# A change to a kernel

A Trainium2 kernel in Tile. Each change is traced through the code before it is run; then its result is given, and at the end why.

## The inputs

From the reference program:

~~~python
kernel_name = 'mk_recurrent_d2_jaxref_r8_3048f7'
~~~

The reference program's inputs, by name, type and shape:

~~~text
L0_attn_x: float32 [16, 512, 128]
L0_attn_w_in: float32 [256, 128]
L0_attn_b_in: float32 [256]
L0_attn_w_a: float32 [128, 1, 32]
L0_attn_b_a: float32 [128]
L0_attn_w_b: float32 [128, 1, 32]
L0_attn_b_b: float32 [128]
L0_attn_w_out: float32 [128, 256]
L0_attn_b_out: float32 [128]
L0_ffn_wqkv: float32 [2, 128, 1536]
L0_ffn_q_scale: float32 [2, 64]
L0_ffn_k_scale: float32 [2, 64]
L0_ffn_wo: float32 [2, 512, 128]
L0_ffn_ln_g: float32 [2, 128]
L0_ffn_ln_b: float32 [2, 128]
L0_ffn_w1: float32 [2, 128, 682]
L0_ffn_b1: float32 [2, 682]
L0_ffn_w2: float32 [2, 341, 128]
L0_ffn_b2: float32 [2, 128]
L1_attn_Wq: float32 [128, 128]
L1_attn_bq: float32 [128]
L1_attn_Wk: float32 [128, 128]
L1_attn_bk: float32 [128]
L1_attn_Wv: float32 [128, 128]
L1_attn_bv: float32 [128]
L1_attn_Wo: float32 [128, 128]
L1_attn_bo: float32 [128]
L1_ffn_gamma_x: float32 [128]
L1_ffn_gamma_slot: float32 [128]
L1_ffn_slot_embeds: float32 [8, 64, 128]
L1_ffn_w1: float32 [128, 512]
L1_ffn_w2: float32 [512, 128]
~~~

## The kernel

This version passes the check below. Parts that the changes do not touch are left out, as marked.

~~~python
from contextlib import ExitStack
import numpy as np
import concourse.bass as bass
import concourse.tile as tile
from concourse import mybir
from concourse.masks import make_identity
F32 = mybir.dt.float32
F32R = mybir.dt.float32r
AF = mybir.ActivationFunctionType
ALU = mybir.AluOpType
AX = mybir.AxisListType
PSUM = bass.MemoryType.PSUM
DRAM = bass.MemoryType.DRAM
T = 512
D = 128
NW = 6
WS = 96
HID = 341
CH = [(0, 128), (128, 128), (256, 85)]
BIG = 1.0e30
ISQ8 = 1.0 / float(np.sqrt(8.0))
SQ128 = float(np.sqrt(128.0))
NBUF = {
    "s0": 2, "q0": 4, "B0": 2, "hT0": 2, "wq0": 2, "rt0": 2, "kT0": 2, "qT0": 2, "y0": 2, "lg0": 1, "wc0": 1, "o0": 1, "pt0": 1, "xi0": 3,
    "sa": 4, "qka": 2, "QSc": 3, "KSc": 3, "mmc": 1,
    "sd": 5, "ond": 1,
    "sb": 2, "Db": 1, "gmb": 2, "xrb": 2, "xTb": 1, "slb": 1, "prb": 1,
}
NPSUM = {"pq": 1, "sc": 1, "x": 1, "y": 1, "a": 1, "s1": 1, "s2": 1, "pv": 1}
TAGS = {"pq0": "pq", "pq1": "pq", "sc0": "sc", "sc1": "sc", "tr0": "x", "tr1": "y", "aA": "a", "aS1": "a", "aS2": "a", "aM": "a", "s1": "s1", "s2": "s2", "pv": "pv"}
TAIL = {
    ("aA", 2): ["tr0"], ("aA", 1): ["tr0"], ("aM", 2): ["tr1"], ("aM", 1): ["tr1"],
    ("s1", 1): ["s1", "pq0"], ("s2", 1): ["s2", "sc0"], ("s2", 2): ["s2", "sc0"],
}
TLS = True
CONV = 1.8
CONV0 = -0.2
TOT = {"C": 204.0, "P": 11.0, "L0": 93.0, "A": 24.0, "S1": 57.0, "S2": 52.6, "M": 33.0}
PLAN = [['L0', 0.0, 0.98], ['L0b', 1.4137, 0.98], ['A', 2.6025, 0.5], ['S1', 3.27875, 0.9696], ['S2', 3.8427842671143075, 0.98], ['M', 3.2785282551938075, 0.95]]
def tables():
# ... lines 41 to 46 left out
    power = (t - f(T // 2)) / f(32.0)
    sc = base[None, :] ** power[:, None]
    cos, sin = np.cos(fr), np.sin(fr)
    rot = np.stack(
        [
            np.concatenate([cos * sc, cos * sc], 1),
            np.concatenate([-sin * sc, sin * sc], 1),
            np.concatenate([cos / sc, cos / sc], 1),
            np.concatenate([-sin / sc, sin / sc], 1),
        ]
    ).astype(f)
# ... lines 58 to 77 left out
    for p in range(2):
        mask[:64, p] = m0 if p == 0 else m
        mask[64:, p] = m
    rot = np.ascontiguousarray(rot.reshape(4, 4, 128, 64).transpose(2, 0, 1, 3)).reshape(128, 1024)
    return rot, rope, mask.reshape(128, 256), col
def bc_row(ap, parts):
    return ap.rearrange("(o d) -> o d", o=1).to_broadcast([parts, ap.shape[0]])
def body(ctx, tc, a):
    nc = tc.nc
    NB = a["x"].shape[0]
    V, S, G, PE = nc.vector, nc.scalar, nc.gpsimd, nc.tensor
    dma = nc.sync.dma_start
    bcp = NW * NB
    const = ctx.enter_context(tc.tile_pool(name="const", bufs=1))
    dram = ctx.enter_context(tc.tile_pool(name="dram", bufs=1, space=DRAM))
    psb = ctx.enter_context(tc.tile_pool(name="psB", bufs=1, space=PSUM))
    def pst(par, nm):
        g = TAGS[("s1", "s2", "aA", "pv")[par]]
        return psb.tile([128, 512], F32, tag=g, name=nm, bufs=NPSUM[g])
    s0d = dram.tile([NB, T, D], F32, name="s0d")
    xnd = dram.tile([NB, 128, 512], F32, name="xnd")
    xnTd = dram.tile([NB, 128, 512], F32, name="xnTd")
    part = dram.tile([WS // 4, bcp, 512], F32, name="part")
    ident = const.tile([128, 128], F32, name="ident")
    make_identity(nc, ident)
    mhalf = const.tile([128, 16], F32, name="mhalf")
    G.memset(mhalf, -0.5)
    def layer_stats(pool, src, par, nm):
        st = pool.tile([128, 4, 6], F32, tag=f"st{par}", name=f"st{nm}")
        mv = pool.tile([128, 4, 2], F32, tag=f"mv{par}", name=f"mv{nm}")
        for p in range(4):
            V.bn_stats(st[:, p, :], src[:, p, :])
            V.bn_aggr(mv[:, p, :], st[:, p, :])
        ve = pool.tile([128, 4], F32, tag=f"ve{par}", name=f"ve{nm}")
        V.tensor_scalar(ve, mv[:, :, 1], 1e-5, None, ALU.add)
        rs = pool.tile([128, 4], F32, tag=f"rs{par}", name=f"rs{nm}")
        G.tensor_tensor(rs, ve, mhalf[:, 0:4], ALU.pow)
        return mv, rs
    def normalise(dst, src, mv, rs):
        for p in range(4):
            V.tensor_scalar(dst[:, p, :], src[:, p, :], mv[:, p, 0:1], rs[:, p : p + 1], ALU.subtract, ALU.mult)
    def transpose4(dst, src, par, nm, eng):
        pt = pst(par, nm)
        for p in range(4):
            PE.transpose(pt[:, p * 128 : p * 128 + 128], src(p), ident)
        eng(dst, pt)
    wo = const.tile([128, 2, 4, 128], F32, name="wo")
    w1h = const.tile([128, 2, 2 * HID], F32R, name="w1h")
    w1l = const.tile([128, 2, 2 * HID], F32R, name="w1l")
    w2 = const.tile([128, 2, 3, 128], F32, name="w2")
    b1 = const.tile([128, 2, 2, 3], F32, name="b1")
    rot = const.tile([128, 2, 2, 4, 2, 64], F32, name="rot")
    maskf = const.tile([128, 2, 128], F32, name="maskf")
    wqd = dram.tile([2, 4, 128, 2, 384], F32R, name="wqd")
    wk0 = ctx.enter_context(tc.tile_pool(name="wk0", bufs=2))
    hbuf, vbuf = [], []
    for l in range(2):
        t = wk0.tile([128, 4, 128], F32, name=f"hbuf{l}", bufs=1)
# ... lines 136 to 138 left out
        for i in range(2):
            v = wk0.tile([128, 4, 2, 65], F32, name=f"vbuf{l}{i}", bufs=1)
            vs = wk0.tile([128, 4, 2, 65], F32, name=f"vsbuf{l}{i}", bufs=1)
            for t in (v, vs):
                G.memset(t[:, :, :, 64:65], 1.0)
            G.memset(vs[0:64, 0], 0.0)
            vb.append((v, vs))
        vbuf.append(vb)
    qks, Vts = {}, []
    mxd = dram.tile([2, 4, 2, 2048], F32R, name="mxd")
    scq = dram.tile([2, 512, 512], F32R, name="scq")
    sck = dram.tile([2, 512, 2, 512], F32R, name="sck")
    x1d = dram.tile([4, T, D], F32, name="x1d")
    pools = {"0": wk0}
    cnt = [0, 0]
    def mk(sid, b, dflt):
        def tl(shape, tag, dt=F32):
            cnt[0] += 1
            tg = f"{tag}{sid}"
            return pools[sid].tile(shape, dt, tag=tg, name=f"{tag}{sid}_{b}_{cnt[0]}", bufs=NBUF.get(tg, 2))
        def pt_(nm, tag=dflt):
            cnt[0] += 1
            alt = TAIL.get((tag, NB - b))
            if alt:
                tag = alt[cnt[1] % len(alt)]
                cnt[1] += 1
            return psb.tile([128, 512], F32, tag=TAGS[tag], name=f"{nm}{sid}_{b}_{cnt[0]}", bufs=NPSUM[TAGS[tag]])
        def quad(src, nm, tag=dflt):
            pt = pt_(nm, tag)
            for p in range(4):
                PE.transpose(pt[:, p * 128 : p * 128 + 128], src(p), ident)
            return pt
        def split(pt, tag):
            t = tl([128, 2, 512], tag, F32R)
            S.copy(t[:, 0, :], pt)
            V.tensor_tensor(t[:, 1, :], pt, t[:, 0, :].bitcast(F32), ALU.subtract)
            return t
        return tl, pt_, quad, split
    def mm3(out, lh, ll, rh, rl, start=True, stop=True):
        PE.matmul(out, lh, rh, start=start, stop=False)
        PE.matmul(out, lh, rl, start=False, stop=False)
        PE.matmul(out, ll, rh, start=False, stop=stop)
    def setup():
        tl, pt_, quad, split = mk("0", 0, "tr0")
        lg = tl([128, 4], "lg")
        dma(out=lg, in_=a["lgb"])
        dma(out=b1.rearrange("p l k j -> p (l k j)"), in_=a["b1p"])
        wcol = tl([128, 1], "wc")
        dma(out=wcol, in_=a["wcol"])
        dma(out=maskf.rearrange("p i k -> p (i k)"), in_=a["mask"])
        qkb = tl([128, 2, 2, 64], "q")
        dma(out=qkb.rearrange("p l i d -> p (l i d)"), in_=bc_row(a["qks"], 128))
        V.tensor_scalar(qkb[:, :, 0, :], qkb[:, :, 0, :], 8.0, None, ALU.mult)
        rt = tl([128, 4, 4, 64], "rt")
        dma(out=rt.rearrange("p i n d -> p (i n d)"), in_=a["rot"])
        yield 1
        for l in range(2):
            for i in range(4):
                sc = qkb[:, l, i // 2, :]
                if i % 2:
                    for k in range(2):
                        V.tensor_tensor(
                            rot[:, l, 1, :, i // 2, 32 * k : 32 * k + 32], rt[:, i, :, 32 * k : 32 * k + 32],
                            sc[:, None, 32 - 32 * k : 64 - 32 * k].to_broadcast([128, 4, 32]), ALU.mult,
                        )
                else:
                    V.tensor_tensor(rot[:, l, 0, :, i // 2, :], rt[:, i], sc[:, None, :].to_broadcast([128, 4, 64]), ALU.mult)
            for c in range(4):
                w = tl([128, 384], "s")
                dma(out=w, in_=a["wqkv"][l, :, 384 * c : 384 * c + 384])
                wt = tl([128, 2, 384], "wq", F32R)
                V.tensor_copy(wt[:, 0, :], w)
                V.tensor_tensor(wt[:, 1, :], w, wt[:, 0, :].bitcast(F32), ALU.subtract)
                dma(out=wqd[l, c].bitcast(F32), in_=wt.bitcast(F32))
                yield 1
            dma(out=wo[:, l], in_=a["wo"][l].rearrange("(c p) d -> p c d", p=128))
            w1 = tl([128, 2 * HID], "rt")
            dma(out=w1, in_=a["w1"][l])
            dma(out=w2[:, l].rearrange("p j d -> p (j d)"), in_=a["w2p"][l])
            V.tensor_scalar(w2[:, l, 2, :], w2[:, l, 2, :], wcol, None, ALU.mult)
            for k in range(2):
                for j, (r, n) in enumerate(CH):
                    pb = pt_("pb")
                    PE.matmul(pb[:n, 0:1], w1[:, k * HID + r : k * HID + r + n], lg[:, 2 * l + 1 : 2 * l + 2], start=True, stop=True)
                    V.tensor_tensor(b1[:n, l, k, j : j + 1], b1[:n, l, k, j : j + 1], pb[:n, 0:1], ALU.add)
            V.tensor_scalar(w1, w1, lg[:, 2 * l : 2 * l + 1], None, ALU.mult)
            V.tensor_copy(w1h[:, l, :], w1)
            V.tensor_tensor(w1l[:, l, :], w1, w1h[:, l, :].bitcast(F32), ALU.subtract)
            yield 1
    def load_x(tl, b, tag):
        x = tl([128, 4, 128], tag)
        dma(out=x, in_=a["x"][b].rearrange("(n p) d -> p n d", p=128))
        return x
    def layer(b, l, box):
        tl, pt_, quad, split = mk("0", b, f"tr{l}")
        if l == 0:
            xf = tl([128, 4, 128], "xi")
            dma(out=xf, in_=xnd[b].rearrange("t (p d) -> t p d", p=4))
            box[b] = xf
        xf = box[b]
        def shift(src):
            h = hbuf[l]
            dma(out=h[:, :, 0:64], in_=src[:, :, 0:64])
            dma(out=h[1:128, :, 64:128], in_=src[0:127, :, 64:128])
            dma(out=h[0:1, 1:4, 64:128], in_=src[127:128, 0:3, 64:128])
            return h
        yield 1
        if l == 0:
# ... lines 247 to 249 left out
            dma(out=hs[64:128, 1:512], in_=xnTd[b, 64:128, 0:511])
        else:
            hs = pt_("hT")
            PE.matmul(hs[64:128, 0:1], ident[0:64, 64:128], ident[0:64, 0:1], start=True, stop=True)
            for p in range(4):
                n = 128 if p < 3 else 127
                PE.transpose(hs[0:64, p * 128 : p * 128 + 128], xf[:, p, 0:64], ident)
                PE.matmul(hs[64:128, p * 128 + 1 : p * 128 + 1 + n], xf[:n, p, 64:128], ident[:n, :n], start=True, stop=True)
        hT = split(hs, "hT")
        oT = tl([128, 4, 512], "B")
        yield 2
        def proj(c):
# ... lines 262 to 264 left out
            rt = tl([128, 4, 4, 64], "rt")
            v, vs = vbuf[l][c % 2]
            for p2 in range(0, 4, 2):
                qk = tl([128, 2, 256], "q")
                for i in range(2):
                    p = p2 + i
                    pq = pt_("pq", f"pq{l}")
                    cs = slice(p * 128, p * 128 + 128)
                    mm3(pq[:, 0:384], hT[:, 0, cs], hT[:, 1, cs], wq[:, 0, :], wq[:, 1, :])
                    S.copy(qk[:, i, :], pq[:, 0:256])
                    S.copy(v[:, p, :, 0:64], pq[:, 256:384].rearrange("t (h d) -> t h d", h=2))
                    yield 1.3
                ps = slice(p2, p2 + 2)
                V.tensor_tensor(
                    rt[:, ps].rearrange("t p (i h) d -> t p i h d", i=2), qk.rearrange("t p (i h d) -> t p i h d", i=2, h=2),
                    rot[:, l, 0, ps, :, None, :].to_broadcast([128, 2, 2, 2, 64]), ALU.mult,
                )
                t2 = tl([128, 2, 2, 2, 2, 32], "q")
                V.tensor_tensor(
                    t2, qk.rearrange("t p (i h s d) -> t p i h s d", i=2, h=2, s=2)[:, :, :, :, ::-1, :],
                    rot[:, l, 1, ps].rearrange("t p i (s d) -> t p i s d", s=2)[:, :, :, None, :, :].to_broadcast([128, 2, 2, 2, 2, 32]), ALU.mult,
                )
                sq = tl([128, 8, 64], "q")
                S.activation(sq, qk.rearrange("t p (g d) -> t (p g) d", d=64), AF.Square)
                V.tensor_reduce(ss[:, ps, :].rearrange("t p g -> t (p g)"), sq, AX.X, ALU.add)
                rf = rt[:, ps].rearrange("t p g d -> t (p g d)")
                G.tensor_tensor(rf, rf, t2.rearrange("t p i h s d -> t (p i h s d)"), ALU.add)
            dma(out=vs[0:64, 1:4], in_=v[64:128, 0:3])
            dma(out=vs[64:128], in_=v[0:64])
# ... lines 294 to 300 left out
        def turn(c):
            rt, v, vs = pj.pop(c)
            qT = tl([128, 512], "qT")
            S.copy(qT, quad(lambda p: rt[:, p, 0:2, :].rearrange("t g d -> t (g d)"), "qT"))
            yield 1
            kT = tl([128, 512], "kT")
            S.copy(kT, quad(lambda p: rt[:, p, 2:4, :].rearrange("t g d -> t (g d)"), "kT"))
            yield 1
            pj[c] = (qT, kT, v, vs)
        def attend(c):
            qT, kT, v, vs = pj.pop(c)
            o = tl([128, 4, 2, 64], "o")
            for hh in range(2):
                r0 = 64 * hh
                sc = pt_("sc", f"sc{l}")
                s4 = sc.rearrange("t (p k) -> t p k", p=4)
                for u in range(8):
                    q0 = 64 * (u % 2)
                    k0 = 64 * max(u - 1, 0)
                    PE.matmul(
                        s4[q0 : q0 + 64, u // 2, :],
                        qT[r0 : r0 + 64, 64 * u : 64 * u + 64],
                        kT[r0 : r0 + 64, k0 : k0 + 128] if u else kT[r0 : r0 + 64, None, 0:64].to_broadcast([64, 2, 64]),
                        start=True, stop=True,
                    )
                yield 1.2
                m = tl([128, 4], "m")
                pr = tl([128, 4, 128], "s")
                for p in range(4):
                    V.tensor_tensor_reduce(pr[:, p, :], s4[:, p, :], maskf[:, min(p, 1), :], -1.0, BIG, ALU.add, ALU.min, m[:, p : p + 1])
                for p in range(4):
                    S.activation(pr[:, p, :], pr[:, p, :], AF.Exp, bias=m[:, p : p + 1], scale=-1.0)
                yield 1.5
                prT = tl([128, 512], "pt")
                S.copy(prT, quad(lambda p: pr[:, p, :], "prT"))
                yield 0.6
                po3 = pt_("po")[:, 0:260].rearrange("t (p d) -> t p d", p=4)
                for u in range(8):
                    PE.matmul(
                        po3[64 * (u % 2) : 64 * (u % 2) + 64, u // 2, :],
                        prT[:, 64 * u : 64 * u + 64],
                        (v if u % 2 else vs)[:, u // 2, hh, :],
                        start=True, stop=True,
                    )
                ri = tl([128, 4], "ri")
# ... lines 346 to 366 left out
        mv, rs = layer_stats(wk0, h, "_0", f"C{b}{l}")
        hn = tl([128, 4, 128], "s")
        normalise(hn, h, mv, rs)
        yield 3
        hnT = split(quad(lambda p: hn[:, p, :], "hnT"), "hT")
        hh = tl([128, 3, 512], "B")
        G.memset(hh[64:128, 2, :], 16.0)
        yield 2
        for j, (r, n) in enumerate(CH):
            pg = pt_("pg")
            cs = slice(HID + r, HID + r + n)
            mm3(pg[:n], w1h[:, l, cs], w1l[:, l, cs], hnT[:, 0, :], hnT[:, 1, :])
            V.tensor_scalar(hh[:n, j, :], pg[:n], b1[:n, l, 1, j : j + 1], None, ALU.add)
            yield 0.8
        S.activation(hh, hh, AF.Gelu)
        for j, (r, n) in enumerate(CH):
            pa = pt_("pa")
            cs = slice(r, r + n)
            mm3(pa[:n], w1h[:, l, cs], w1l[:, l, cs], hnT[:, 0, :], hnT[:, 1, :])
            V.scalar_tensor_tensor(hh[:n, j, :], pa[:n], b1[:n, l, 0, j : j + 1], hh[:n, j, :], ALU.add, ALU.mult)
            yield 0.8
        pw = pt_("pw2")
        for p in range(4):
            for j, (r, n) in enumerate(CH):
                n1 = 86 if j == 2 else n
                PE.matmul(pw[:, p * 128 : p * 128 + 128], hh[:n1, j, p * 128 : p * 128 + 128], w2[:n1, l, j, :], start=(j == 0), stop=(j == 2))
        V.tensor_tensor(xf, xf, pw.rearrange("t (p d) -> t p d", p=4), ALU.add)
        yield 3
    def pre(b):
        g0 = box.pop(b)
        tl, pt_, quad, split = mk("a", b, "aA")
        x = load_x(tl, b, "s")
        s0 = tl([128, 4, 128], "s")
        dma(out=s0, in_=s0d[b].rearrange("(n p) d -> p n d", p=128))
        th = tl([128, 4, 128], "s")
        S.activation(th, g0, AF.Tanh, scale=0.5)
        V.scalar_tensor_tensor(th, th, 1.0, g0, ALU.add, ALU.mult)
        G.tensor_tensor(th, th, s0, ALU.mult)
        x1 = tl([128, 4, 128], "s")
        V.scalar_tensor_tensor(x1, th, 0.5, x, ALU.mult, ALU.add)
        dma(out=x1d[b % 4].rearrange("(n p) d -> p n d", p=128), in_=x1)
        yield 3
        mv, rs = layer_stats(pools["a"], x1, "_a", f"D{b}")
        xn1 = tl([128, 4, 128], "s")
        normalise(xn1, x1, mv, rs)
        nn = tl([128, 4], "nn")
        V.tensor_tensor(nn, mv[:, :, 1], rs, ALU.mult)
        V.tensor_tensor(nn, nn, rs, ALU.mult)
        V.tensor_scalar(nn, nn, 128.0, 1e-24, ALU.mult, ALU.max)
        rr = tl([128, 4], "rr")
        G.tensor_tensor(rr, nn, mhalf[:, 0:4], ALU.pow)
        V.tensor_scalar(rr, rr, SQ128, None, ALU.mult)
        xr = mk("b", b, "aM")[0]([128, 4, 129], "xr")
        G.memset(xr[:, :, 128:129], 1.0)
        for p in range(4):
            V.tensor_scalar(xr[:, p, 0:128], xn1[:, p, :], rr[:, p : p + 1], None, ALU.mult)
        xrs[b] = xr
        yield 3
        xnT = tl([128, 512], "s")
        S.copy(xnT, quad(lambda p: xn1[:, p, :], "xnT"))
        yield 1
        qk = [tl([128, 4, 128], "qk") for _ in range(2)]
        Vt = Vts[b % 2]
        for p in range(4):
            py = pt_("py")
            PE.matmul(py[:, :384], xnT[:, p * 128 : p * 128 + 128], wl1, start=True, stop=True)
            yb = tl([128, 48, 4, 2], "s")
            V.tensor_tensor(yb.rearrange("t h i e -> t (h i e)"), py[:, :384], bl1, ALU.add)
            t1 = tl([128, 48, 2, 4], "s")
            t2 = tl([128, 48, 2, 4], "s")
            for k_, t in ((0, t1), (1, t2)):
                G.tensor_tensor(
                    t, yb[:, :, None, :, k_].to_broadcast([128, 48, 2, 4]),
                    rope[:, k_, p].rearrange("t (a i) -> t a i", a=2)[:, None, :, :].to_broadcast([128, 48, 2, 4]), ALU.mult,
                )
            t1f = t1.rearrange("t h a i -> t (h a i)")
            t2f = t2.rearrange("t h a i -> t (h a i)")
            for i in range(2):
                G.tensor_tensor(qk[i][:, p, :], t1f[:, 128 * i : 128 * i + 128], t2f[:, 128 * i : 128 * i + 128], ALU.add)
            G.tensor_tensor(
                Vt[:, p, 0:144].rearrange("t (h r) -> t h r", r=9)[:, :, 0:8], t1f[:, 256:384].rearrange("t (h i) -> t h i", i=8),
                t2f[:, 256:384].rearrange("t (h i) -> t h i", i=8), ALU.add,
            )
            yield 2
        sc_ = (
            scq[b % 2].rearrange("(a s j r) t -> s j a r t", a=8, s=2, j=4),
            sck[b % 2].rearrange("(a s j r) c t -> s j c a r t", a=8, s=2, j=4),
        )
        for i in range(2):
            pq = quad(lambda p: qk[i][:, p, :], "pqk")
            hi = tl([128, 512], "s", F32R)
            S.copy(hi, pq)
            lo = tl([128, 512], "s", F32R)
            V.tensor_tensor(lo, pq, hi.bitcast(F32), ALU.subtract)
            for j, t in enumerate((hi, lo, hi) if i else (hi, hi, lo)):
                for k_ in range(2):
                    dst = sc_[1][k_, j, k_] if i else sc_[0][k_, j]
                    dma(out=dst.bitcast(F32), in_=t[64 * k_ : 64 * k_ + 64].bitcast(F32))
            yield 3
    def first(b):
        tl, pt_, quad, split = mk("c", b, "aS1")
        for G_ in range(4):
            QS = tl([128, 512], "QS", F32R)
            KS = tl([128, 2, 512], "KS", F32R)
            for t, src in ((QS, scq), (KS, sck)):
                G.dma_start(out=t, in_=src[b % 2, 128 * G_ : 128 * G_ + 128])
            mx = tl([128, 4, 4], "mx")
            yield 2
            for qt in range(4):
                for g in range(4):
                    sc = pt_("s1", "s1")
                    r0 = 64 * (g // 2)
                    PE.matmul(sc, QS[r0 : r0 + 64, qt * 128 : qt * 128 + 128], KS[r0 : r0 + 64, g % 2, :], start=True, stop=True)
                    V.tensor_reduce(mx[:, g, qt : qt + 1], sc, AX.X, ALU.max)
                    yield 0.7
            pm = pt_("pm")
            PE.transpose(pm[:16, 0:128], mx.rearrange("t g q -> t (g q)"), ident)
            mm = tl([16, 2, 128], "mm", F32R)
            S.activation(mm[:, 0, :], pm[:16, 0:128], AF.Copy, scale=-1.0)
            V.scalar_tensor_tensor(mm[:, 1, :], pm[:16, 0:128], -1.0, mm[:, 0, :].bitcast(F32), ALU.mult, ALU.subtract)
            dst = mxd[b % 2, G_]
            dma(out=dst.rearrange("j (n t) -> n j t", t=128).bitcast(F32), in_=mm.bitcast(F32))
            for j in range(2):
                G.dma_start(out=QS.rearrange("(g r) t -> r g t", r=32)[24 + j], in_=dst[j].rearrange("(g t) -> g t", g=4))
            qks[b, G_] = (QS, KS)
            yield 1
    def second(b):
        tl, pt_, quad, split = mk("d", b, "aS2")
        on = tl([128, 4, 2, 4, 2, 8], "on")
        Vt = Vts[b % 2]
        for G_ in range(4):
            QS, KS = qks.pop((b, G_))
            pv = pt_("pv", "pv")
            for kt in range(4):
                es = []
                for g in range(4):
                    sc = pt_("s2", "s2")
                    r0 = 64 * (g // 2)
                    PE.matmul(sc, KS[r0 : r0 + 64, g % 2, kt * 128 : kt * 128 + 128], QS[r0 : r0 + 64, :], start=True, stop=True)
                    e = tl([128, 512], "s")
                    S.activation(e, sc, AF.Exp, scale=ISQ8)
                    es.append(e)
                    yield 0.6
                for g in range(4):
                    hd = 8 * (g % 2) + 2 * G_ + g // 2
                    q = 2 * (g % 2) + g // 2
                    PE.matmul(
                        pv[32 * q : 32 * q + 32, :], Vt[:, kt, 9 * hd : 9 * hd + 32], es[g],
                        start=(kt == 0), stop=(kt == 3),
                    )
            ou = tl([128, 512], "s")
            S.copy(ou, pv)
            yield 0.5
            pu4 = quad(lambda p: ou[:, p * 128 : p * 128 + 128], "pu").rearrange("t (p g r) -> t p g r", p=4, g=4)
            ri = tl([128, 4, 4], "ri1")
            V.reciprocal(ri, pu4[:, :, :, 8])
            V.tensor_tensor(
                on[:, :, :, G_].rearrange("t p s h r -> t p s (h r)"), pu4[:, :, :, 0:8],
                ri[:, :, :, None].to_broadcast([128, 4, 4, 8]), ALU.mult,
            )
            yield 0.8
        x1 = tl([128, 4, 128], "s")
        dma(out=x1, in_=x1d[b % 4].rearrange("(n p) d -> p n d", p=128))
        o5 = on.rearrange("t p s a h (i e) -> t p (s a h) i e", e=2)
        t1 = tl([128, 4, 16, 2, 4], "s")
        t2 = tl([128, 4, 16, 2, 4], "s")
        for k_, t in ((0, t1), (1, t2)):
            for hf in range(2):
                G.tensor_tensor(
                    t[:, :, :, hf, :], o5[:, :, :, :, k_],
                    rope[:, 2 + k_, :, None, 4 * hf : 4 * hf + 4].to_broadcast([128, 4, 16, 4]), ALU.mult,
                )
        ao = tl([128, 4, 128], "s")
        G.tensor_tensor(ao.rearrange("t p c -> t (p c)"), t1.rearrange("t p h a i -> t (p h a i)"), t2.rearrange("t p h a i -> t (p h a i)"), ALU.add)
        yield 3
        aoT = tl([128, 512], "s")
        S.copy(aoT, quad(lambda p: ao[:, p, :], "aoT"))
        pw = pt_("pwo")
        for p in range(4):
            PE.matmul(pw[:, p * 128 : p * 128 + 128], aoT[:, p * 128 : p * 128 + 128], wol1, start=True, stop=True)
        s1 = tl([128, 4, 128], "s")
        V.tensor_tensor(s1, pw.rearrange("t (p d) -> t p d", p=4), bol1[:, None, :].to_broadcast([128, 4, 128]), ALU.add)
        yield 2
        gm, rc = prs.pop(b)
        G.tensor_tensor(s1, s1, gm, ALU.mult)
        for p in range(4):
            V.scalar_tensor_tensor(x1[:, p, :], s1[:, p, :], rc[:, p : p + 1], x1[:, p, :], ALU.mult, ALU.add)
        yield 2
        dma(out=a["out"][b].rearrange("(n p) d -> p n d", p=128), in_=x1)
        yield 0
    def moe(b, xrs, prs):
        xr = xrs.pop(b)
        tl, pt_, quad, split = mk("b", b, "aM")
        xrT = split(quad(lambda p: xr[:, p, 0:128], "xrT"), "xT")
        yield 1
        Dx = tl([128, 4, 512], "D")
        for k_ in range(4):
            pl = pt_("plT")
            cs = slice(k_ * 128, k_ * 128 + 128)
            mm3(pl, seh[:, cs], sel[:, cs], xrT[:, 0, :], xrT[:, 1, :])
            m = tl([128, 1], "m")
            V.tensor_reduce(m, pl, AX.X, ALU.max, negate=True)
            e = tl([128, 512], "s")
            S.activation(e, pl, AF.Exp, bias=m)
            pe = pt_("plTT")
            for p in range(4):
                PE.transpose(pe[:, p * 128 : p * 128 + 128], e[:, p * 128 : p * 128 + 128], ident)
            S.copy(Dx[:, :, cs], pe.rearrange("t (p s) -> t p s", p=4))
            yield 2
        sl = tl([128, 4, 128], "sl")
        for s2 in range(2):
            psl = pt_("psl")
            for i in range(2):
                st_ = 2 * s2 + i
                for p in range(4):
                    PE.matmul(psl[:, i * 129 : i * 129 + 129], Dx[:, p, st_ * 128 : st_ * 128 + 128], xr[:, p, :], start=(p == 0), stop=(p == 3))
            rc = tl([128, 2], "rc")
            V.reciprocal(rc, psl[:, 0:258].rearrange("s (i d) -> s i d", i=2)[:, :, 128])
            for i in range(2):
                S.activation(sl[:, 2 * s2 + i, :], psl[:, i * 129 : i * 129 + 128], AF.Copy, scale=rc[:, i : i + 1])
            yield 2
        slT = tl([128, 512], "s")
        S.copy(slT, quad(lambda p: sl[:, p, :], "slT"))
        yield 1
        hf_ = tl([128, 4, 512], "D")
        for j in range(4):
            ph = pt_("ph")
            PE.matmul(ph, wf1[:, j * 128 : j * 128 + 128], slT, start=True, stop=True)
            S.copy(hf_[:, j, :], ph)
            yield 1
        S.activation(hf_, hf_, AF.Gelu)
        yield 1
        prx = tl([128, 4, 129], "pr")
        G.memset(prx[:, :, 128:129], 1.0)
        pp = pt_("pp")
        for st_ in range(4):
            for j in range(4):
                PE.matmul(pp[:, st_ * 128 : st_ * 128 + 128], hf_[:, j, st_ * 128 : st_ * 128 + 128], wf2[:, j, :], start=(j == 0), stop=(j == 3))
        S.copy(prx[:, :, 0:128], pp.rearrange("s (a d) -> s a d", a=4))
        gm = tl([128, 4, 128], "gm")
# ... lines 607 to 629 left out
    def conv():
        with ExitStack() as st:
            big = st.enter_context(tc.tile_pool(name="big", bufs=1))
            wk = st.enter_context(tc.tile_pool(name="wk", bufs=2))
            winT = big.tile([128, 256], F32, name="winT")
            dma(out=winT, in_=a["w_inT"])
            binb = big.tile([128, 2, 128], F32, name="binb")
            for k in range(2):
                dma(out=binb[:, :, 64 * k : 64 * k + 64], in_=bc_row(a["b_in"], 128).rearrange("p (k c j) -> p k c j", k=2, c=2)[:, k])
            bab = big.tile([bcp, 2, 128], F32, name="bab")
            dma(out=bab[:, 0, :], in_=bc_row(a["b_a"], bcp))
            dma(out=bab[:, 1, :], in_=bc_row(a["b_b"], bcp))
            woutT = big.tile([128, 2, 128], F32, name="woutT")
# ... lines 643 to 645 left out
            boutb = big.tile([bcp, 128], F32, name="boutb")
            dma(out=boutb, in_=bc_row(a["b_out"], bcp))
            Z = big.tile([128, 128, WS], F32, name="Z")
            xnTs = []
            for i in range(2):
                t = big.tile([128, 32 + T + 64], F32, name=f"xnTp{i}")
                V.memset(t, 0.0)
                xnTs.append(t)
            for ck in range(2):
                wc = winT.rearrange("p (k c j) -> p c k j", k=2, c=2)[:, ck]
                for b in range(NB):
                    xnT = xnTs[b % 2]
                    if ck == 0:
                        xt = wk.tile([128, 4, 128], F32, tag="xA", name=f"xA{b}")
# ... lines 660 to 683 left out
                for g in range(13):
                    c0 = 5 * g
                    n = min(5, 64 - c0)
                    tp = wk.tile([128, 2, 5, WS], F32, tag="toep", name=f"toep{ck}_{g}")
                    res = []
                    for k, nm in enumerate(("wpad_a", "wpad_b")):
# ... lines 690 to 695 left out
                        cv = wk.tile([bcp, 5, WS], F32, tag=f"cv{k}", name=f"cv{ck}_{g}_{k}", bufs=1)
# ... lines 697 to 702 left out
                        th = wk.tile([bcp, 5, WS], F32, tag=f"th{k}", name=f"th{ck}_{g}_{k}", bufs=1)
# ... lines 704 to 711 left out
                for q in range(WS // 4):
# ... lines 713 to 716 left out
                    yt = wk.tile([128, 4, bcp], F32, tag="yt", name=f"yt{ck}_{q}")
                    S.copy(yt, ptv)
                    so = wk.tile([bcp, 512], F32, tag="so", name=f"so{ck}_{q}")
# ... lines 720 to 730 left out
                    else:
                        V.tensor_tensor(
                            so.rearrange("p (i d) -> p i d", i=4), po[:bcp].rearrange("p (i d) -> p i d", i=4),
                            boutb[:, None, :].to_broadcast([bcp, 4, 128]), ALU.add,
                        )
                        dma(out=part[q], in_=so)
# ... lines 737 to 739 left out
    def late():
        nonlocal rope, wl1, bl1, wol1, bol1, wf1, wf2, seh, sel
        const2 = ctx.enter_context(tc.tile_pool(name="const2", bufs=1))
        pers = ctx.enter_context(tc.tile_pool(name="pers", bufs=1))
        for i in range(2):
            Vt = pers.tile([128, 4, 168], F32, name=f"Vt{i}")
            G.memset(Vt, 1.0)
            Vts.append(Vt)
        wk1 = ctx.enter_context(tc.tile_pool(name="wk1", bufs=2))
        for k in "abcd":
            pools[k] = wk1
        def tmp(shape, nm):
            return wk1.tile(shape, F32, tag="sa", name=nm, bufs=NBUF["sa"])
        ow = tmp([128, 512], "ow")
        V.memset(ow, 1.0)
        zw = tmp([128, 512], "zw")
        V.memset(zw, 0.0)
        for i in range(2):
            q5 = scq[i].rearrange("(a s j r) t -> s j a r t", a=8, s=2, j=4)
            k5 = sck[i].rearrange("(a s j r) c t -> s j c a r t", a=8, s=2, j=4)
            for k in range(2):
                dma(out=q5[k, 3].bitcast(F32), in_=zw[0:64])
                for q in range(4):
                    dma(out=sck[i, 128 * q : 128 * q + 128, k].bitcast(F32), in_=zw)
            for k in range(2):
                dma(out=k5[k, 3, k, :, 0:2].bitcast(F32), in_=ow[0:16])
        rope = const2.tile([128, 4, 4, 8], F32, name="rope")
        wl1 = const2.tile([128, 384], F32, name="wl1")
        bl1 = const2.tile([128, 384], F32, name="bl1")
        wol1 = const2.tile([128, 128], F32, name="wol1")
        bol1 = const2.tile([128, 128], F32, name="bol1")
        wf1 = const2.tile([128, 512], F32, name="wf1")
        wf2 = const2.tile([128, 4, 128], F32, name="wf2")
        seh = const2.tile([128, 512], F32R, name="seh")
        sel = const2.tile([128, 512], F32R, name="sel")
        for i in range(4):
            dma(out=rope[:, i], in_=a["rope"][i].rearrange("(n p) d -> p n d", p=128))
        for i, nm in enumerate("qkv"):
            dma(out=wl1[:, i * 128 : i * 128 + 128], in_=a[f"W{nm}T"])
            dma(out=bl1[:, i * 128 : i * 128 + 128], in_=bc_row(a[f"b{nm}"], 128))
        dma(out=wol1, in_=a["WoT"])
        dma(out=bol1, in_=bc_row(a["bo"], 128))
        dma(out=wf1, in_=a["wf1"])
        dma(out=wf2, in_=a["wf2"].rearrange("(j p) d -> p j d", p=128))
        gx = const2.tile([128, 2], F32, name="gx")
        dma(out=gx[:, 0:1], in_=a["gamma_x"].rearrange("(p o) -> p o", o=1))
        dma(out=gx[:, 1:2], in_=a["gamma_slot"].rearrange("(p o) -> p o", o=1))
        V.tensor_scalar(wf1, wf1, gx[:, 0:1], None, ALU.mult)
        gg = const2.tile([128, 1], F32, name="gg")
        V.tensor_tensor(gg, gx[:, 0:1], gx[:, 1:2], ALU.mult)
        se = tmp([128, 4, 128], "se")
        dma(out=se, in_=a["slots"].rearrange("(n p) d -> p n d", p=128))
        sq = tmp([128, 4, 128], "sesq")
        ss = const2.tile([128, 4], F32, name="sess")
# ... lines 794 to 796 left out
        sr = const2.tile([128, 4], F32, name="sesr")
# ... lines 798 to 820 left out
        t, k, b, nm, ln, gen = heapq.heappop(heap)
# ... lines 822 to 825 left out
def arrays_of(inputs):
    g = lambda n: np.ascontiguousarray(np.asarray(inputs[n]))
    tr = lambda n: np.ascontiguousarray(np.asarray(inputs[n]).T)
    rot, rope, mask, wcol = tables()
    b1p = np.zeros((128, 2, 2, 3), np.float32)
    w2p = np.zeros((2, 128, 3, 128), np.float32)
    for j, (r, n) in enumerate(CH):
        for k in range(2):
            b1p[:n, :, k, j] = g("L0_ffn_b1")[:, k * HID + r : k * HID + r + n].T
        w2p[:, :n, j] = g("L0_ffn_w2")[:, r : r + n]
    w2p[:, 85, 2] = g("L0_ffn_b2")
    lgb = np.stack([g("L0_ffn_ln_g"), g("L0_ffn_ln_b")], 1).reshape(4, 128).T
    def wpad(n):
        w = np.asarray(inputs[n])
        return np.pad(w.reshape(w.shape[0], w.shape[2]), ((0, 0), (96, 96)))
    return {
        "x": g("L0_attn_x"),
        "w_inT": tr("L0_attn_w_in"),
        "b_in": g("L0_attn_b_in"),
        "wpad_a": wpad("L0_attn_w_a"),
        "b_a": g("L0_attn_b_a"),
        "wpad_b": wpad("L0_attn_w_b"),
        "b_b": g("L0_attn_b_b"),
        "w_outT": tr("L0_attn_w_out"),
        "b_out": g("L0_attn_b_out"),
        "wqkv": np.ascontiguousarray(g("L0_ffn_wqkv").reshape(2, 128, 3, 4, 128).transpose(0, 1, 3, 2, 4)).reshape(2, 128, 1536),
        "wo": g("L0_ffn_wo"),
        "w1": g("L0_ffn_w1"),
        "WqT": tr("L1_attn_Wq"),
        "bq": g("L1_attn_bq"),
        "WkT": tr("L1_attn_Wk"),
        "bk": g("L1_attn_bk"),
        "WvT": tr("L1_attn_Wv"),
        "bv": g("L1_attn_bv"),
        "WoT": tr("L1_attn_Wo"),
        "bo": g("L1_attn_bo"),
        "gamma_x": g("L1_ffn_gamma_x"),
        "gamma_slot": g("L1_ffn_gamma_slot"),
        "slots": g("L1_ffn_slot_embeds").reshape(512, 128),
        "wf1": g("L1_ffn_w1"),
        "wf2": g("L1_ffn_w2"),
        "b1p": b1p.reshape(128, 12),
        "w2p": w2p.reshape(2, 128, 384),
        "lgb": np.ascontiguousarray(lgb),
        "qks": np.stack([g("L0_ffn_q_scale"), g("L0_ffn_k_scale")], 1).reshape(256),
        "rot": rot,
        "rope": rope,
        "mask": mask,
        "wcol": wcol,
    }
def program(arrays):
    import concourse.bacc as bacc
    nc = bacc.Bacc("TRN2", target_bir_lowering=False, num_devices=1)
    a = {}
    named = {}
    for k, v in arrays.items():
        named[f"in_{k}_dram"] = v
        a[k] = nc.dram_tensor(f"in_{k}_dram", v.shape, mybir.dt.from_np(v.dtype), kind="ExternalInput").ap()
    a["out"] = nc.dram_tensor("out_0_dram", arrays["x"].shape, F32, kind="ExternalOutput").ap()
    with tile.TileContext(nc, schedule_with_timeline_sim=TLS) as tc, ExitStack() as ctx:
        body(ctx, tc, a)
    return nc, named
def kernel(**inputs):
    from concourse.bass_utils import run_bass_kernel_spmd
    nc, named = program(arrays_of(inputs))
    r = run_bass_kernel_spmd(nc, [named], core_ids=[0])
    return r.results[0]["out_0_dram"]
~~~

## The check

Each version is built for the chip and then run in the instruction-level simulator with its race detector on. The run must end, and the outputs must be finite and agree with the reference within bounds. A version can fail by a data race, a semaphore race, a deadlock, NaN or inf, wrong values, a read of memory that it has not written, or a refusal by the build. The simulator fills memory that was never written with NaN and refuses most reads of bytes that still belong to an earlier tile. Tile gives a tile its slot at its first write; tiles of one tag take their slots in the order in which the code first writes them, while other ready work may be reordered; a deadlock over slots is found when the kernel is built.

## Change 1, to the kernel above

~~~diff
--- before.py
+++ after.py
@@ -23,15 +23,11 @@
 NBUF = {
     "s0": 2, "q0": 4, "B0": 2, "hT0": 2, "wq0": 2, "rt0": 2, "kT0": 2, "qT0": 2, "y0": 2, "lg0": 1, "wc0": 1, "o0": 1, "pt0": 1, "xi0": 3,
     "sa": 4, "qka": 2, "QSc": 3, "KSc": 3, "mmc": 1,
-    "sd": 5, "ond": 1,
+    "sd": 3, "ed": 3, "ond": 1,
     "sb": 2, "Db": 1, "gmb": 2, "xrb": 2, "xTb": 1, "slb": 1, "prb": 1,
 }
-NPSUM = {"pq": 1, "sc": 1, "x": 1, "y": 1, "a": 1, "s1": 1, "s2": 1, "pv": 1}
-TAGS = {"pq0": "pq", "pq1": "pq", "sc0": "sc", "sc1": "sc", "tr0": "x", "tr1": "y", "aA": "a", "aS1": "a", "aS2": "a", "aM": "a", "s1": "s1", "s2": "s2", "pv": "pv"}
-TAIL = {
-    ("aA", 2): ["tr0"], ("aA", 1): ["tr0"], ("aM", 2): ["tr1"], ("aM", 1): ["tr1"],
-    ("s1", 1): ["s1", "pq0"], ("s2", 1): ["s2", "sc0"], ("s2", 2): ["s2", "sc0"],
-}
+NPSUM = {"g": 4, "s1": 1, "s2": 1, "pv": 1}
+TAIL = {("s1", 1): ["s1", "g"]}
 TLS = True
 CONV = 1.8
 CONV0 = -0.2
@@ -92,8 +88,17 @@
     dram = ctx.enter_context(tc.tile_pool(name="dram", bufs=1, space=DRAM))
     psb = ctx.enter_context(tc.tile_pool(name="psB", bufs=1, space=PSUM))
     def pst(par, nm):
-        g = TAGS[("s1", "s2", "aA", "pv")[par]]
+        g = ("s1", "pv", "s2", "s2")[par]
+        if g == "s2":
+            return pair(nm)[:, 0, :]
         return psb.tile([128, 512], F32, tag=g, name=nm, bufs=NPSUM[g])
+    def pair(nm):
+        return psb.tile([128, 2, 512], F32, tag="s2", name=nm, bufs=NPSUM["s2"])
+    def behind(later, earlier):
+        tc.add_manual_dep(
+            later.ins, earlier.ins.name, mybir.DependencyInfo(mybir.DependencyClass.NoSync, mybir.DependencyReason.DATA),
+            reason="one group",
+        )
     s0d = dram.tile([NB, T, D], F32, name="s0d")
     xnd = dram.tile([NB, 128, 512], F32, name="xnd")
     xnTd = dram.tile([NB, 128, 512], F32, name="xnTd")
@@ -147,11 +152,11 @@
     qks, Vts = {}, []
     mxd = dram.tile([2, 4, 2, 2048], F32R, name="mxd")
     scq = dram.tile([2, 512, 512], F32R, name="scq")
-    sck = dram.tile([2, 512, 2, 512], F32R, name="sck")
+    sck = dram.tile([2, 512, 512], F32R, name="sck")
     x1d = dram.tile([4, T, D], F32, name="x1d")
     pools = {"0": wk0}
     cnt = [0, 0]
-    def mk(sid, b, dflt):
+    def mk(sid, b, dflt="g"):
         def tl(shape, tag, dt=F32):
             cnt[0] += 1
             tg = f"{tag}{sid}"
@@ -162,7 +167,7 @@
             if alt:
                 tag = alt[cnt[1] % len(alt)]
                 cnt[1] += 1
-            return psb.tile([128, 512], F32, tag=TAGS[tag], name=f"{nm}{sid}_{b}_{cnt[0]}", bufs=NPSUM[TAGS[tag]])
+            return psb.tile([128, 512], F32, tag=tag, name=f"{nm}{sid}_{b}_{cnt[0]}", bufs=NPSUM[tag])
         def quad(src, nm, tag=dflt):
             pt = pt_(nm, tag)
             for p in range(4):
@@ -179,7 +184,7 @@
         PE.matmul(out, lh, rl, start=False, stop=False)
         PE.matmul(out, ll, rh, start=False, stop=stop)
     def setup():
-        tl, pt_, quad, split = mk("0", 0, "tr0")
+        tl, pt_, quad, split = mk("0", 0)
         lg = tl([128, 4], "lg")
         dma(out=lg, in_=a["lgb"])
         dma(out=b1.rearrange("p l k j -> p (l k j)"), in_=a["b1p"])
@@ -230,7 +235,7 @@
         dma(out=x, in_=a["x"][b].rearrange("(n p) d -> p n d", p=128))
         return x
     def layer(b, l, box):
-        tl, pt_, quad, split = mk("0", b, f"tr{l}")
+        tl, pt_, quad, split = mk("0", b)
         if l == 0:
             xf = tl([128, 4, 128], "xi")
             dma(out=xf, in_=xnd[b].rearrange("t (p d) -> t p d", p=4))
@@ -268,7 +273,7 @@
                 qk = tl([128, 2, 256], "q")
                 for i in range(2):
                     p = p2 + i
-                    pq = pt_("pq", f"pq{l}")
+                    pq = pt_("pq")
                     cs = slice(p * 128, p * 128 + 128)
                     mm3(pq[:, 0:384], hT[:, 0, cs], hT[:, 1, cs], wq[:, 0, :], wq[:, 1, :])
                     S.copy(qk[:, i, :], pq[:, 0:256])
@@ -312,7 +317,7 @@
             o = tl([128, 4, 2, 64], "o")
             for hh in range(2):
                 r0 = 64 * hh
-                sc = pt_("sc", f"sc{l}")
+                sc = pt_("sc")
                 s4 = sc.rearrange("t (p k) -> t p k", p=4)
                 for u in range(8):
                     q0 = 64 * (u % 2)
@@ -394,7 +399,7 @@
         yield 3
     def pre(b):
         g0 = box.pop(b)
-        tl, pt_, quad, split = mk("a", b, "aA")
+        tl, pt_, quad, split = mk("a", b)
         x = load_x(tl, b, "s")
         s0 = tl([128, 4, 128], "s")
         dma(out=s0, in_=s0d[b].rearrange("(n p) d -> p n d", p=128))
@@ -416,7 +421,7 @@
         rr = tl([128, 4], "rr")
         G.tensor_tensor(rr, nn, mhalf[:, 0:4], ALU.pow)
         V.tensor_scalar(rr, rr, SQ128, None, ALU.mult)
-        xr = mk("b", b, "aM")[0]([128, 4, 129], "xr")
+        xr = mk("b", b)[0]([128, 4, 129], "xr")
         G.memset(xr[:, :, 128:129], 1.0)
         for p in range(4):
             V.tensor_scalar(xr[:, p, 0:128], xn1[:, p, :], rr[:, p : p + 1], None, ALU.mult)
@@ -450,7 +455,7 @@
             yield 2
         sc_ = (
             scq[b % 2].rearrange("(a s j r) t -> s j a r t", a=8, s=2, j=4),
-            sck[b % 2].rearrange("(a s j r) c t -> s j c a r t", a=8, s=2, j=4),
+            sck[b % 2].rearrange("(a s j r) t -> s j a r t", a=8, s=2, j=4),
         )
         for i in range(2):
             pq = quad(lambda p: qk[i][:, p, :], "pqk")
@@ -460,14 +465,13 @@
             V.tensor_tensor(lo, pq, hi.bitcast(F32), ALU.subtract)
             for j, t in enumerate((hi, lo, hi) if i else (hi, hi, lo)):
                 for k_ in range(2):
-                    dst = sc_[1][k_, j, k_] if i else sc_[0][k_, j]
-                    dma(out=dst.bitcast(F32), in_=t[64 * k_ : 64 * k_ + 64].bitcast(F32))
+                    dma(out=sc_[i][k_, j].bitcast(F32), in_=t[64 * k_ : 64 * k_ + 64].bitcast(F32))
             yield 3
     def first(b):
-        tl, pt_, quad, split = mk("c", b, "aS1")
+        tl, pt_, quad, split = mk("c", b)
         for G_ in range(4):
             QS = tl([128, 512], "QS", F32R)
-            KS = tl([128, 2, 512], "KS", F32R)
+            KS = tl([128, 512], "KS", F32R)
             for t, src in ((QS, scq), (KS, sck)):
                 G.dma_start(out=t, in_=src[b % 2, 128 * G_ : 128 * G_ + 128])
             mx = tl([128, 4, 4], "mx")
@@ -475,8 +479,8 @@
             for qt in range(4):
                 for g in range(4):
                     sc = pt_("s1", "s1")
-                    r0 = 64 * (g // 2)
-                    PE.matmul(sc, QS[r0 : r0 + 64, qt * 128 : qt * 128 + 128], KS[r0 : r0 + 64, g % 2, :], start=True, stop=True)
+                    rs = slice(32 * g, 32 * g + 32)
+                    PE.matmul(sc, QS[rs, qt * 128 : qt * 128 + 128], KS[rs, :], start=True, stop=True)
                     V.tensor_reduce(mx[:, g, qt : qt + 1], sc, AX.X, ALU.max)
                     yield 0.7
             pm = pt_("pm")
@@ -491,29 +495,40 @@
             qks[b, G_] = (QS, KS)
             yield 1
     def second(b):
-        tl, pt_, quad, split = mk("d", b, "aS2")
+        tl, pt_, quad, split = mk("d", b)
         on = tl([128, 4, 2, 4, 2, 8], "on")
         Vt = Vts[b % 2]
         for G_ in range(4):
             QS, KS = qks.pop((b, G_))
             pv = pt_("pv", "pv")
+            def values(kt, es, after):
+                for g in (2, 3, 0, 1):
+                    hd = 8 * (g % 2) + 2 * G_ + g // 2
+                    q = 2 * (g % 2) + g // 2
+                    mm = PE.matmul(
+                        pv[32 * q : 32 * q + 32, :], Vt[:, kt, 9 * hd : 9 * hd + 32], es[g // 2][:, g % 2, :],
+                        start=(kt == 0), stop=(kt == 3),
+                    )
+                    if after is not None:
+                        behind(mm, after)
+                    after = mm
+            held = None
             for kt in range(4):
                 es = []
-                for g in range(4):
-                    sc = pt_("s2", "s2")
-                    r0 = 64 * (g // 2)
-                    PE.matmul(sc, KS[r0 : r0 + 64, g % 2, kt * 128 : kt * 128 + 128], QS[r0 : r0 + 64, :], start=True, stop=True)
-                    e = tl([128, 512], "s")
+                for h in range(2):
+                    sc = pair(f"s2d_{b}_{G_}_{kt}_{h}")
+                    for i in range(2):
+                        rs = slice(64 * h + 32 * i, 64 * h + 32 * i + 32)
+                        mm = PE.matmul(sc[:, i, :], KS[rs, kt * 128 : kt * 128 + 128], QS[rs, :], start=True, stop=True)
+                    if held:
+                        values(*held, mm)
+                        held = None
+                    e = tl([128, 2, 512], "e")
                     S.activation(e, sc, AF.Exp, scale=ISQ8)
                     es.append(e)
-                    yield 0.6
-                for g in range(4):
-                    hd = 8 * (g % 2) + 2 * G_ + g // 2
-                    q = 2 * (g % 2) + g // 2
-                    PE.matmul(
-                        pv[32 * q : 32 * q + 32, :], Vt[:, kt, 9 * hd : 9 * hd + 32], es[g],
-                        start=(kt == 0), stop=(kt == 3),
-                    )
+                    yield 1.2
+                held = (kt, es)
+            values(*held, None)
             ou = tl([128, 512], "s")
             S.copy(ou, pv)
             yield 0.5
@@ -528,16 +543,15 @@
         x1 = tl([128, 4, 128], "s")
         dma(out=x1, in_=x1d[b % 4].rearrange("(n p) d -> p n d", p=128))
         o5 = on.rearrange("t p s a h (i e) -> t p (s a h) i e", e=2)
-        t1 = tl([128, 4, 16, 2, 4], "s")
-        t2 = tl([128, 4, 16, 2, 4], "s")
-        for k_, t in ((0, t1), (1, t2)):
+        t12 = tl([128, 2, 4, 16, 2, 4], "e")
+        for k_ in range(2):
             for hf in range(2):
                 G.tensor_tensor(
-                    t[:, :, :, hf, :], o5[:, :, :, :, k_],
+                    t12[:, k_, :, :, hf, :], o5[:, :, :, :, k_],
                     rope[:, 2 + k_, :, None, 4 * hf : 4 * hf + 4].to_broadcast([128, 4, 16, 4]), ALU.mult,
                 )
         ao = tl([128, 4, 128], "s")
-        G.tensor_tensor(ao.rearrange("t p c -> t (p c)"), t1.rearrange("t p h a i -> t (p h a i)"), t2.rearrange("t p h a i -> t (p h a i)"), ALU.add)
+        G.tensor_tensor(ao.rearrange("t p c -> t (p c)"), t12[:, 0].rearrange("t p h a i -> t (p h a i)"), t12[:, 1].rearrange("t p h a i -> t (p h a i)"), ALU.add)
         yield 3
         aoT = tl([128, 512], "s")
         S.copy(aoT, quad(lambda p: ao[:, p, :], "aoT"))
@@ -556,7 +570,7 @@
         yield 0
     def moe(b, xrs, prs):
         xr = xrs.pop(b)
-        tl, pt_, quad, split = mk("b", b, "aM")
+        tl, pt_, quad, split = mk("b", b)
         xrT = split(quad(lambda p: xr[:, p, 0:128], "xrT"), "xT")
         yield 1
         Dx = tl([128, 4, 512], "D")
@@ -573,7 +587,7 @@
                 PE.transpose(pe[:, p * 128 : p * 128 + 128], e[:, p * 128 : p * 128 + 128], ident)
             S.copy(Dx[:, :, cs], pe.rearrange("t (p s) -> t p s", p=4))
             yield 2
-        sl = tl([128, 4, 128], "sl")
+        sl = tl([128, 4, 128], "pr")
         for s2 in range(2):
             psl = pt_("psl")
             for i in range(2):
@@ -756,13 +770,11 @@
         V.memset(zw, 0.0)
         for i in range(2):
             q5 = scq[i].rearrange("(a s j r) t -> s j a r t", a=8, s=2, j=4)
-            k5 = sck[i].rearrange("(a s j r) c t -> s j c a r t", a=8, s=2, j=4)
+            k5 = sck[i].rearrange("(a s j r) t -> s j a r t", a=8, s=2, j=4)
             for k in range(2):
                 dma(out=q5[k, 3].bitcast(F32), in_=zw[0:64])
-                for q in range(4):
-                    dma(out=sck[i, 128 * q : 128 * q + 128, k].bitcast(F32), in_=zw)
-            for k in range(2):
-                dma(out=k5[k, 3, k, :, 0:2].bitcast(F32), in_=ow[0:16])
+                dma(out=k5[k, 3, :, 2:8].bitcast(F32), in_=zw[0:48])
+                dma(out=k5[k, 3, :, 0:2].bitcast(F32), in_=ow[0:16])
         rope = const2.tile([128, 4, 4, 8], F32, name="rope")
         wl1 = const2.tile([128, 384], F32, name="wl1")
         bl1 = const2.tile([128, 384], F32, name="bl1")
~~~

### Trace

1. The diff, hunk by hunk.
 - `NBUF`: `sd` goes from 5 to 3, and `ed` is new with 3.
 - `NPSUM`/`TAGS`/`TAIL`: `TAGS` goes; PSUM tags are now `g` 4, `s1` 1, `s2` 1, `pv` 1. Only `("s1", 1)` alternates.
 - `pst`, `pair`, `behind`: `s2` becomes a two-bank tile `[128, 2, 512]`; a manual-dependency helper appears.
 - `sck` loses its `c` axis. `mk` defaults to `g`, and callers drop their tags.
 - `pre`: K is scattered into the smaller `sck`.
 - `first`: `KS` is `[128, 512]`; operands are 32-row slices.
 - `second`: exps are paired, value matmuls are delayed one `kt`, and `t12` sits in tag `e`.
 - `moe`: `sl` uses tag `pr`.
 - `late`: `sck` is initialised with zeros and ones in the new shape.

2. PSUM size. `g` takes 4 banks, `s1` 1, `s2` one tile of 2×512×4 = 4096 bytes = 2 banks, `pv` 1. The sum is 8 banks of 2 KiB, exactly the memory. It fits.

3. SBUF size per partition. `sd` gives back 2×2048 = 4096 bytes. `ed` adds 3×4096 = 12288. `KSc` gives back 3×2048 = 6144. The `slb` slot gives back 2048. The net is 12288−4096−6144−2048 = 0. `pr` is sized by 4×129 floats, and `sl` is smaller. No growth.

4. Row layout of `sck`. `(a s j r)` with a=8, s=2, j=4 leaves r = 512/64 = 8. A group of 128 rows holds two `a` and two `s`, so a block of 32 rows is (j, r) and its index is g = 2·a_local + s. Formerly `r0 = 64 * (g // 2)` took both `s` and a zeroed half of `KS` removed the other. Now `rs = slice(32 * g, 32 * g + 32)` takes only the needed block. For g=3: rows 96:128, a_local 1, s 1, head 8·1+2·G_+1, which equals `hd = 8 * (g % 2) + 2 * G_ + g // 2`. The products agree.

5. Are all rows of the new `sck` written? `pre` writes j=0,1,2 through `sc_[i][k_, j]`, an 8×8×512 block from 64 partitions, as the Q side already did. `late` writes j=3: `k5[k, 3, :, 2:8]` is 8×6×512 from `zw[0:48]` (48 rows), and `k5[k, 3, :, 0:2]` is 8×2×512 from `ow[0:16]`. Both `k` values and both `i` are covered. Element counts match, and the ones copy had the same form of split, 8×2 rows from 16. Nothing stays NaN. Rows 24 and 25 of each block are ones, facing the negated maximum that `first` puts at `[24 + j]` of `QS`. Rows 26:32 are zero on both sides.

6. Matmul legality. The operands start at partition 0, 32, 64 or 96 with 32 rows each, and `lhsT` and `rhs` share the start. The Trainium skill's TensorE page allows row tiles at exactly those starts. The output is 512 fp32 in one bank: `sc[:, i, :]`.

7. Could two row tiles write one bank at the same time, a PSUM collision? In `second`, i=0 and i=1 use different row tiles, but they write `sc[:, 0, :]` and `sc[:, 1, :]`, two banks. The next pair needs the sole `s2` slot, freed by the Exp. In `first`, each tile on `s1` waits for the `tensor_reduce` of the previous; in the tail the alternate tile is a separate `g` bank. The `pv` matmuls all use 128 rows and differ in column tile, which may share a bank, and `start` clears only the quadrant written. No collision.

8. The Exp reads `sc` as `[128, 2, 512]`, across two banks. The skill's advanced-details page says one instruction may read multiple PSUM banks, and 1024 elements are below 4K. Each partition reads both halves, and both were written.

9. `values` by hand. kt=0: e0 and e1 are written, `held = (0, [e0, e1])`. kt=1, h=0: two score matmuls, `values(0, es, mm)`, then e2 is written into slot 3. kt=1, h=1: e3 can take e1's slot, whose readers stand earlier in the code. kt=2, h=0: `values(1)` reads e2 and e3, then e4 can take e0's old slot. kt=3: held is flushed for kt=2 at h=0, and `values(*held, None)` handles kt=3 with `stop`. Every kt is used once; `start` is only at 0. The index `es[g // 2][:, g % 2, :]` is h, i, which matches rows 64h+32i.

10. Does the manual chain make a cycle? `behind(mm, after)` always names an instruction traced earlier on the same engine. The first `pv` matmul of kt=0 waits for the score matmul of kt=1, h=0, which waits for the `s2` slot, which needs Exp(kt=0, h=1). That Exp needs only e1's slot. Nothing points back to `values(0)`. The argument order, later instruction and then earlier name, follows the documented from/to form. No loop of waits arises.

11. Slots of `sd` = 3. After the loop, `ou` is dead; `x1` and one of `ao`, `aoT` are live together at most, since `quad` reads `ao` before `aoT` is written. `s1` then reuses a slot, leaving `x1`, `s1`. Three are enough. The score loop's yields per G_ sum to 8×1.2 = 9.6, the same as 16×0.6, so the pace against `TOT` holds. Stage S2 spans 0.98 of a period, and the next batch reaches its first `ou` only after 9.6 units. `t12` has 1024 floats, equal to `e`, and `ao` reads it before the next yield.

12. Slots of `g` = 4 shared by all stages but `conv`. Which tiles stay live over a yield? In `attend`, `sc` is written, `yield 1.2`, then read. L0 and L0b can each hold one. The printed uses of `pq`, `pg`, `pa`, `py`, `pqk`, `pl`, `pe`, `psl`, `ph`, `pp`, `pm`, `pu`, `pwo` read the tile before yielding. At most two are held plus the one in work: 3 ≤ 4. Lines 346 to 366 are not printed.

13. `pst` now maps par 2 and 3 to the single `s2` slot. `pair(nm)[:, 0, :]` still slices and rearranges like a bank. A deadlock would need both parities live at once in `conv` or `late`; those calls are left out, so no finding rests on them. Leftover old tag names could likewise only be in unprinted lines.

14. `sl` and `prx` share one `pr` slot. `sl` is last read by `quad(lambda p: sl[:, p, :], "slT")`, ahead of `G.memset(prx[:, :, 128:129], 1.0)`. The order permits the reuse. `prx` readers are unprinted but precede the next batch's `sl`.

15. Weighing. No printed line yields a fault. The riskiest new access is the three-slot `e` ring with delayed readers, closed by `values(*held, mm)` standing before the next `e` is written. What remains is the unprinted use of `pst` and of `g` tiles. The forecast is that this version passes.

Verdict before the run: it passes the check (chance of passing: 82 in 100).

### Result

The version passed the check. It also gave the right result on a Trainium2 chip.

## Why change 1 passed

A near version deadlocked:

~~~text
DeadlockException: Deadlock detected!
Tile xi0_6_2324_12529 (needed by I-12530, InstDMACopy from kernel.py::241) is waiting for a slot of tag 'xi0' of pool 'wk0' (bufs=3); all of that tag's slots are held by xi0_3_788_5998, xi0_4_1250_7949, xi0_5_1787_10239.
Tile wq0_5_1803_10297 (needed by I-10298, InstDMACopy from kernel.py::268) is waiting for a slot of tag 'wq0' of pool 'wk0' (bufs=2); all of that tag's slots are held by wq0_3_1621_9534, wq0_3_1725_9958.
Tile xrb_4_2675_14025 (needed by I-14026, InstMemset from kernel.py::425) is waiting for a slot of tag 'xrb' of pool 'wk1' (bufs=2); all of that tag's slots are held by xrb_2_1601_9445, xrb_3_2138_11735.
[cut]
~~~

From that version to this one:

~~~diff
--- before.py
+++ after.py
@@ -544,14 +544,13 @@
         dma(out=x1, in_=x1d[b % 4].rearrange("(n p) d -> p n d", p=128))
         o5 = on.rearrange("t p s a h (i e) -> t p (s a h) i e", e=2)
-        t1 = tl([128, 4, 16, 2, 4], "s")
-        t2 = tl([128, 4, 16, 2, 4], "s")
-        for k_, t in ((0, t1), (1, t2)):
+        t12 = tl([128, 2, 4, 16, 2, 4], "e")
+        for k_ in range(2):
             for hf in range(2):
                 G.tensor_tensor(
-                    t[:, :, :, hf, :], o5[:, :, :, :, k_],
+                    t12[:, k_, :, :, hf, :], o5[:, :, :, :, k_],
                     rope[:, 2 + k_, :, None, 4 * hf : 4 * hf + 4].to_broadcast([128, 4, 16, 4]), ALU.mult,
                 )
         ao = tl([128, 4, 128], "s")
-        G.tensor_tensor(ao.rearrange("t p c -> t (p c)"), t1.rearrange("t p h a i -> t (p h a i)"), t2.rearrange("t p h a i -> t (p h a i)"), ALU.add)
+        G.tensor_tensor(ao.rearrange("t p c -> t (p c)"), t12[:, 0].rearrange("t p h a i -> t (p h a i)"), t12[:, 1].rearrange("t p h a i -> t (p h a i)"), ALU.add)
         yield 3
         aoT = tl([128, 512], "s")
~~~

The place that could most easily break is the tail of `second`, because `"sd"` falls from 5 to 3. There `x1` takes an `s` slot first and keeps it until the output `dma`.

In the near version `t1` and `t2` also came from tag `s`. The `G.tensor_tensor` that first writes `ao` reads both of them, so `x1`, `t1`, `t2` and `ao` need four slots at once. With three, `ao` waits for a slot that only its own write could free. With `"sd": 5` the earlier kernel had room for all four.

The line that keeps this version right is `t12 = tl([128, 2, 4, 16, 2, 4], "e")`. It leaves `x1` and `ao` in `s`, then `aoT` as the third, and `s1` can take the slot of `ao` once the transposes have read it. The `e` slot frees because this batch's earlier `e` tiles have their readers in `values`, traced before the tail.

The printed part of the message names only `xi0`, `wq0` and `xrb`. These are likely waits behind the stuck tail, and the `s` wait of pool `wk1` is likely in the cut part. The two versions differ only in these lines. The deciding rule is Tile's slot rule: a slot is taken at first write and held until the tile's last access.

The trace in hindsight. The forecast was right. Step 11 decided it: `x1`, `ao`, `aoT` fit in three slots, and `t12` sits in `e`. It did not spell out that `t1` and `t2` in `s` would make four. Step 15 ranked the `e` ring as riskiest, and step 9 closes that ring soundly; the near version shows the `s` count mattered as well.

Step 12 rested partly on left-out lines, and step 13 left open the `pst` calls in `conv` and `late`. The passing build settles both for slot deadlock, and the passing run covers the merged `g` and `s2` tags. Step 14 also leaned on unprinted readers of `prx`, now settled. The chip run gave the right result as well.

To carry over. When a change lowers a tag's `bufs`, count at the tightest instruction every tile of that tag still to be read plus the one being first written, including long-lived ones such as `x1`. Moving operands to another tag needs the same count there.
